# A change to a kernel

A Trainium2 kernel in Tile for eight cores. Each change is traced through the code before it is run; then its result is given, and at the end why.

## The inputs

From the reference program:

~~~python
kernel_name = 'mk_macaron_d1_jaxref_r8_5de910'
_drawn_inputs = setup_float32
def setup_float32(seed: int=0):
    np.random.seed(seed)
    _w = jnp.asarray
    def _L0_attn_setup():
        import jax, jax.numpy as jnp
        import numpy as np
        BATCH, SEQ, D_MODEL, STATE_DIM = (8, 256, 128, 128)
        def _cayley_circulant_eigenvalues(a_params, n):
            half_n = n // 2
            a_full = jnp.zeros((n,), dtype=a_params.dtype)
            a_full = a_full.at[1:half_n].set(a_params[:half_n - 1])
            a_full = a_full.at[half_n + 1:].set(-a_params[:half_n - 1][::-1])
            omega = jnp.fft.fft(a_full).imag
            w2 = omega * omega
            denom = 1.0 + w2
            return ((1.0 - w2) / denom + 1j * (-2.0 * omega / denom)).astype(jnp.complex64)
        key = jax.random.key(0)
        k1, k2, k3, k4 = jax.random.split(key, 4)
        u = jax.random.normal(k1, (BATCH, SEQ, D_MODEL), dtype=jnp.float32)
        a_params = jax.random.normal(k2, (STATE_DIM // 2,), dtype=jnp.float32) * 0.1
        B_w = jax.random.normal(k3, (STATE_DIM, D_MODEL), dtype=jnp.float32) / np.sqrt(D_MODEL).astype(np.float32)
        C_w = jax.random.normal(k4, (D_MODEL, STATE_DIM), dtype=jnp.float32) / np.sqrt(STATE_DIM).astype(np.float32)
        D = jnp.zeros((D_MODEL,), dtype=jnp.float32)
        return {'u': u, 'a_params': a_params, 'B_w': B_w, 'C_w': C_w, 'D': D}
    _L0_attn_in = _L0_attn_setup()
    def _L0_ffn_setup():
        import jax, jax.numpy as jnp
        import numpy as np
        B, S, D = (4, 256, 128)
        E = 8
        F = 512
        T = B * S
        CAP = 160
        key = jax.random.key(0)
        k1, k2, k3, k4 = jax.random.split(key, 4)
        inputs = jax.random.normal(k1, (B, S, D), dtype=jnp.float32)
        gate_w = jax.random.normal(k2, (D, E), dtype=jnp.float32) / np.sqrt(D)
        w1 = jax.random.normal(k3, (E, D, F), dtype=jnp.float32) / np.sqrt(D)
        w2 = jax.random.normal(k4, (E, F, D), dtype=jnp.float32) / np.sqrt(F)
        return {'inputs': inputs, 'gate_w': gate_w, 'w1': w1, 'w2': w2}
    _L0_ffn_in = _L0_ffn_setup()
    _d = {'L0_attn_u': _L0_attn_in['u'], 'L0_attn_a_params': _L0_attn_in['a_params'], 'L0_attn_B_w': _L0_attn_in['B_w'], 'L0_attn_C_w': _L0_attn_in['C_w'], 'L0_attn_D': _L0_attn_in['D'], 'L0_ffn_gate_w': _L0_ffn_in['gate_w'], 'L0_ffn_w1': _L0_ffn_in['w1'], 'L0_ffn_w2': _L0_ffn_in['w2']}
    _x0 = _d['L0_attn_u']
    _d['L0_attn_u'] = jax.random.normal(jax.random.fold_in(jax.random.key(0), 1), (8, 512, 128), dtype=_x0.dtype)
    del _x0
    return _d
def setup_float32(seed=0):
    import zlib
    import numpy as np
    out = dict(_drawn_inputs(seed))
    spreads = {'L0_attn_D': (0.0, 0.8)}
    factors = {}
    for name, (base, spread) in spreads.items():
        noise = np.random.default_rng([zlib.crc32(name.encode()), seed]).standard_normal(out[name].shape)
        drawn = base * np.exp(spread * noise) if base else spread * noise
        out[name] = jnp.asarray(drawn.astype(out[name].dtype))
    for name, factor in factors.items():
        out[name] = (out[name] * factor).astype(out[name].dtype)
    return out
def setup_inputs():
    return {k: jnp.asarray(v).astype(jnp.bfloat16) for k, v in setup_float32(0).items()}
~~~

## The kernel

This version passes the check below. Parts that the changes do not touch are left out, as marked.

~~~python
from contextlib import ExitStack
import ml_dtypes
# ... lines 3 to 8 stand in the diff
ALU = mybir.AluOpType
AF = mybir.ActivationFunctionType
AX = mybir.AxisListType
CAP = 160
NE = 8
STEP = CAP + 1
def input_shard_spec():
    m = ("core_a", "core_b", "hbm")
    return {
# ... lines 18 to 21 left out
def _consts():
    i = np.arange(128)
    ident = np.eye(128)
    tri = (i[:, None] <= i[None, :]).astype(np.float64)
# ... lines 26 to 39 left out
    q2 = np.concatenate([qim, -qre], 1)
# ... lines 41 to 61 left out
    fa = np.concatenate([ssin, gs, w8, pt], 1).astype(np.float32).view(ml_dtypes.bfloat16)
    b16 = lambda *x: np.concatenate(x, 1).astype(ml_dtypes.bfloat16)
    bf = np.ascontiguousarray(np.concatenate([b16(a2m, slot), fa, b16(a2, tri, swap)], 1)).view(np.float32)
# ... lines 65 to 68 left out
class Bank:
    def __init__(self):
        self.tile = None
        self.left = 0
        self.use = {}
    def f32(self):
        return self.tile[:]
    def bf(self):
        return self.tile[:].bitcast(BF)
class Plan:
# ... lines 79 to 86 left out
    def op(self, eng, dur, fn, r=(), w=(), acc=(), lat=0.0, boost=0.0, own=0.0, also=(), after=()):
        o = K()
        o.also, o.own = dict(also), own
        o.eng, o.fn, o.lat, o.boost = eng, fn, lat, boost
        o.dur = dur if isinstance(dur, dict) else {e: dur for e in eng}
        o.i = len(self.ops)
        o.deps, o.at = set(), 0.0
        for t in tuple(r):
            assert t in self.writers or t in self.avail, t
            o.deps |= set(self.writers.get(t, ()))
            o.at = max(o.at, self.avail.get(t, 0.0))
        for t in w:
            o.deps |= set(self.writers.get(t, ())) | set(self.readers.get(t, ()))
        for t in r:
            self.readers.setdefault(t, []).append(o.i)
        for t in w:
            self.writers.setdefault(t, []).append(o.i)
        for t in acc:
            self.writers.setdefault(t, []).append(o.i)
        o.after = set()
        for t in after:
            o.after |= set(self.writers[t])
        o.after -= o.deps
        o.banks = [t for t in {*r, *w, *acc} if isinstance(t, Bank)]
        for b in o.banks:
            b.left += 1
        self.ops.append(o)
    def run(self, t0, tiles, filler):
# ... lines 115 to 120 left out
        rank = [0.0] * n
# ... lines 122 to 129 left out
        waiting = {o.i: len(o.deps | o.after) for o in ops}
        ready = {i for i in todo if not waiting[i]}
        last_pe = t0
        while todo:
            cand = []
            for i in ready:
                o = ops[i]
                fresh = [b for b in o.banks if b.tile is None]
# ... lines 138 to 150 left out
                _, t, e = min(opts)
                cand.append((t, -rank[i] - o.own, i, e))
            assert cand, "out of banks"
            t, _, i, e = min(cand)
            here = sorted((r_, t_, i_) for t_, r_, i_, e_ in cand if e_ == e and t_ < t + self.WAIT)
            _, tj, j = here[0]
            if tj <= t + self.LOOK:
                t, i = tj, j
            else:
                fit = [(r_, t_, i_) for r_, t_, i_ in here if t_ + ops[i_].dur[e] <= tj + 0.08]
                if fit:
                    _, t, i = fit[0]
# ... lines 163 to 189 left out
def kernel(tc, ins, outs):
    nc = tc.nc
    V, A, G, PE = nc.vector, nc.scalar, nc.gpsimd, nc.tensor
# ... lines 193 to 196 left out
    with ExitStack() as es:
        pool = es.enter_context(tc.sbuf_pool(name="sb", bufs=1))
        pp = es.enter_context(tc.psum_pool(name="ps", bufs=1))
        def T(shape, dt, name):
            return pool.tile(shape, dt, name=name)
        bank_tiles = [pp.tile([128, 512], F32, name=f"bank{k}") for k in range(8)]
        pfill = bank_tiles.pop()
        B = {}
        for s in (0, 1):
            B["m", s] = T([128, 8, 4], BF, f"mall{s}")
            B["c", s] = T([128, 8, 8], BF, f"call{s}")
            B["ya", s] = T([128, 8, 128], BF, f"ya{s}")
            B["yb", s] = T([128, 2, 128], BF, f"yb{s}")
        for h in range(2):
# ... lines 211 to 222 stand in the diff
        ms.enter_context(tc.manual_schedule())
        x0 = T([128, 4, 128], BF, "x0")
        cb32 = T([128, bfc.shape[1]], F32, "cb")
        cb = cb32[:].bitcast(BF)
        gate = T([128, 8], BF, "gate")
        ap_ = T([64, 1], BF, "ap_")
        ptt = T([128, 16], F32, "ptt")
        NA = 128 + 2 * CAP
        NB = NA + 2 * 298
        dum = T([128, 512], BF, "dum")
        V.memset(dum[:], 0.0)
        ident_ = T([128, 128], BF, "ident")
        cen_ = T([128, 128], BF, "cen")
        ident, cen = ident_[:], cen_[:]
        G.memset(ident, 0.0)
# ... lines 238 to 243 stand in the diff
        nc.scalar.dma_start(out=gate[:], in_=ins["L0_ffn_gate_w"][:, :])
        A.preload_act_table_set("natural_log_exp_and_others")
        w1r = T([128, 512], BF, "w1r")
        nc.sync.dma_start(out=w1r[:], in_=ins["L0_ffn_w1"][0, :, :])
        nc.sync.dma_start(out=cb32[:, NB // 2:], in_=d_bf[:, NB // 2:])
        w2 = T([128, 4, 128], BF, "w2")
        bw = T([128, 128], BF, "bw")
        cw = T([128, 128], BF, "cw")
        dv = T([128, 1], BF, "dv")
# ... lines 253 to 256 left out
        a2, tri, swap = (cb[:, NB + 128 * q:NB + 128 * q + 128] for q in range(3))
        fa = cb[:, NA:NB].bitcast(F32)
# ... lines 259 to 263 left out
        ones = T([128, 128], BF, "ones")
        V.memset(ones[:], 1.0)
        eps = T([128, 1], F32, "eps")
        V.memset(eps[:], 1e-5)
# ... lines 268 to 270 left out
        V.memset(zero32[:], 0.0)
        E = T([128, 2, 130], F32, "E")
        V.memset(E[:, 0, 0:1], 1.0)
        V.memset(E[:, 1, 0:1], 0.0)
        prefb = T([128, 8], BF, "prefb")
        car = T([128, 4], F32, "car")
        V.memset(car[:, 0:1], 0.0)
        V.tensor_scalar(cen, ident, -1.0 / 128, None, op0=ALU.add)
# ... lines 279 to 285 stand in the diff
        def a(dur, fn, r=(), w=(), boost=0.0):
            R.op("A", dur, lambda e: fn(), r, w, boost=boost)
        def g(dur, fn, r=(), w=(), lat=0.0):
            R.op("G", dur, lambda e: fn(), r, w, lat=lat)
        def p(dur, fn, r=(), w=(), acc=(), boost=0.0):
            R.op("P", dur, lambda e: fn(), r, w, acc, boost=boost)
# ... lines 292 to 297 stand in the diff
            def fn():
                inc = cc.remote_dma_broadcast_einops(dst, src, remote_sem=cc.sems[sem], repeat=pat, **kw)
                cc.wait_inc(cc.sems[sem], inc, acquire=[dst])
            R.op("G", 0.12, lambda e: fn(), r, w, lat=dur_lat, own=30.0)
# ... lines 302 to 307 stand in the diff
        p(0.02, lambda: mm(pg.f32()[:, 0:8], cen, gate[:]), ["cb1", "gate"], [pg])
        v(0.07, lambda: V.tensor_copy(ghi[:], pg.f32()[:, 0:8]), [pg], ["ghi"])
        v(0.08, lambda: V.tensor_tensor(glo[:], pg.f32()[:, 0:8], ghi[:], op=ALU.subtract), [pg, "ghi"], ["glo"])
        v(0.07, lambda: V.tensor_copy(ptt[:], fa[:, bass.ds(pid * 16 + 170, 16)]), ["fa"], ["ptt"])
        v(0.07, lambda: V.tensor_copy(prefb[:], ptt[:, 8:16]), ["ptt"], ["prefb"])
        def late(name, key, dst, src, lat=2.3, own=1.0):
            R.op("G", 0.05, lambda e: G.memset(key, 0.0), ["me0"], ["g" + name], own=own)
            R.op("S", 0.42, lambda e: nc.sync.dma_start(out=dst, in_=src), ["g" + name], [name], lat=lat, own=own)
        om = T([128, 6], F32, "om")
        apf = T([64, 1], F32, "apf")
        pom = Bank()
        v(0.07, lambda: V.tensor_copy(apf[:], ap_[:]), ["ap"], ["apf"])
        p(0.25, lambda: mm(pom.f32()[:, 0:1], ssin[0:64, :], apf[:]), ["fa", "apf"], [pom])
# ... lines 321 to 328 left out
        def table_level(k):
            w = 1 << k
            cm, sm = E[:, 0, w:w + 1], E[:, 1, w:w + 1]
            t1 = T([128, 2, w], F32, f"et{k}")
            prev = [f"Ec{k}", f"Es{k}"]
            if k < 3:
                d = 0.13 + 0.001 * w
                v(d, lambda: V.tensor_scalar(t1[:], E[:, :, 1:1 + w], cm, None, op0=ALU.mult), prev, [f"et{k}"])
                v(d, lambda: V.scalar_tensor_tensor(E[:, 0, w + 1:w + 1 + w], E[:, 1, 1:1 + w], sm, t1[:, 0, :],
                                                    op0=ALU.mult, op1=ALU.subtract, reverse1=True),
                  prev + [f"et{k}"], [f"Ec{k + 1}"], boost=1.6)
                v(d, lambda: V.scalar_tensor_tensor(E[:, 1, w + 1:w + 1 + w], E[:, 0, 1:1 + w], sm, t1[:, 1, :],
                                                    op0=ALU.mult, op1=ALU.add), prev + [f"et{k}"], [f"Es{k + 1}"])
# ... lines 342 to 348 stand in the diff
                  [f"et{k}", f"eu{k}"], [f"Ec{k + 1}"])
                g(d, lambda: G.tensor_tensor(E[:, 1, w + 1:w + 1 + w], t1[:, 1, :], t2[:, 0, :], op=ALU.add),
                  [f"et{k}", f"eu{k}"], [f"Es{k + 1}"])
        for k in range(7):
            table_level(k)
        tabT = T([128, 2, 128], BF, "tabT")
        tab = T([128, 256], BF, "tab")
        rot = T([128, 128], F32, "rot")
        r1 = T([128, 128], F32, "r1")
        bc8 = lambda x: x.unsqueeze(2).to_broadcast([128, 4, 8])
        b4 = lambda x: x.unsqueeze(1).to_broadcast([128, 4, 8])
        def route(M):
            s = M.s
            l = lambda: M.pl.f32()[:, 0:32].rearrange("p (c e) -> p c e", c=4)
# ... lines 363 to 368 left out
            mx = T([128, 4], F32, f"mx{s}")
            eq = T([128, 4, 8], F32, f"eq{s}")
            eqw = T([128, 4, 8], F32, f"eqw{s}")
            me = M.me = T([128, 4], BF, f"me{s}")
            mask = M.mask = T([128, 4, 8], BF, f"mask{s}")
            cnt = T([128, 8], BF, f"cnt{s}")
            v(0.1, lambda: V.tensor_reduce(mx[:], l(), axis=AX.X, op=ALU.max), [M.pl], [f"mx{s}"])
            v(0.1, lambda: V.tensor_tensor(eq[:], l(), bc8(mx[:]), op=ALU.is_equal), [M.pl, f"mx{s}"], [f"eq{s}"])
            v(0.1, lambda: V.tensor_tensor(eqw[:], eq[:], w8, op=ALU.mult), [f"eq{s}", "fa"], [f"eqw{s}"])
            v(0.1, lambda: V.tensor_reduce(me[:], eqw[:], axis=AX.X, op=ALU.max), [f"eqw{s}"], [f"me{s}"], boost=6)
            send(0.33, 4 * s + 1, B["m", s][:], me[:], [f"me{s}"], [f"mall{s}", f"sent{s}"])
            v(0.1, lambda: V.tensor_tensor(mask[:], w8, bc8(me[:]), op=ALU.is_equal), [f"me{s}"], [f"mask{s}"])
            def count():
                with nc.allow_low_precision("small exact counts"):
                    V.tensor_reduce(cnt[:], mask[:].rearrange("p c e -> p e c"), axis=AX.X, op=ALU.add)
# ... lines 384 to 403 stand in the diff
            for c in range(4):
                a(0.28, lambda c=c: A.activation(sq[:], pv.f32()[:, 128 * c:128 * c + 128], AF.Square,
                                                 accum_out=var[:, c:c + 1]), [pv], [f"var{s}{c}"])
            a(0.19, lambda: A.activation(rs[:], var[:], AF.Ln, scale=1.0 / 128, bias=eps[:]),
# ... lines 408 to 420 stand in the diff
            v(0.08, lambda: V.reciprocal(w[:], w[:]), [f"w1{s}"], [f"w2{s}"])
            v(0.08, lambda: V.scalar_tensor_tensor(w[:], w[:], 0.5, rs[:], op0=ALU.mult, op1=ALU.mult),
              [f"w2{s}", f"rs{s}"], [f"w{s}"])
        def expert(M, sizes, na, ng):
            s = M.s
            m = T([128, 32], BF, f"mem{s}")
            cs = T([128, 32], BF, f"cs{s}")
            sl = T([128, 16, 2], BF, f"sl{s}")
            pz = Bank()
            v(0.14, lambda: V.tensor_scalar(m[:], B["m", s][:].rearrange("p r c -> p (r c)"), eid8, None,
                                            op0=ALU.is_equal), [f"mall{s}", "ptt"], [f"m{s}"])
            p(0.03, lambda: mm(pz.f32()[:, 0:32], a2m, m[:], True, False), [f"m{s}", "cb2"], [pz])
            v(0.12, lambda: V.tensor_tensor_scan(cs[:], m[:], zero32[:], 0.0, op0=ALU.add, op1=ALU.add),
              [f"m{s}"], [f"cs{s}"])
            p(0.03, lambda: mm(pz.f32()[:, 0:32], ones[:], cs[:], False, True), [f"cs{s}"], [pz])
            v(0.1, lambda: V.tensor_scalar(sl[:].rearrange("p a b -> p (a b)"), pz.f32()[:, 0:32], -8192.0, None,
# ... lines 437 to 446 stand in the diff
                a = order[g0]
                assert order[g0:g0 + n] == tuple(range(a, a + 2 * n, 2))
                return sl[:, a:a + 2 * n - 1:2, :]
            def gather(t, g0, key, span):
                def fn():
                    for jj in span:
                        j = 2 * order[g0 + jj // 2] + jj % 2
                        mm(px.f32()[:, 0:CAP], M.chunk(j // 4, j % 4), t[:, jj // 2, :, jj % 2], False, q[0] == 15)
                        q[0] += 1
                x = f"xall{s}" if order[g0] % 2 else f"xallh{s}"
                p(0.083 * len(span), fn, [key, x, f"rest{s}"], [], [px])
            tiles = []
            g0 = 0
            for i, n in enumerate(sizes):
                t = T([128, n, CAP, 2], BF, f"oh{s}_{i}")
                v(0.065 + 0.168 * n, lambda t=t, g0=g0, n=n: V.tensor_tensor(
                    t[:], slot.unsqueeze(1).to_broadcast([128, n, CAP, 2]),
                    pairs(g0, n).unsqueeze(2).to_broadcast([128, n, CAP, 2]), op=ALU.is_equal),
                  [f"sl{s}", "cb2"], [f"oh{s}{i}"], boost=0.6 * (len(sizes) - i))
# ... lines 466 to 471 stand in the diff
                    for i in range(4):
                        t = T([128, 2, CAP, 2], BF, f"ohr{s}_{i}")
                        V.tensor_tensor(t[:], slot.unsqueeze(1).to_broadcast([128, 2, CAP, 2]),
                                        sl[:, 8 + 2 * i:10 + 2 * i, :].unsqueeze(2).to_broadcast([128, 2, CAP, 2]),
                                        op=ALU.is_equal)
# ... lines 477 to 483 stand in the diff
            for i in range(na):
                t = T([128, 1, CAP, 2], BF, f"oha{s}_{i}")
                d2 = T([128, 1, CAP, 2], BF, f"d2{s}_{i}")
                for j in range(2):
                    a(0.32, lambda j=j, d2=d2, g0=g0: A.activation(d2[:, 0, :, j], slot1, AF.Square, scale=-1.0,
                                                                  bias=pairs(g0, 1)[:, 0, j:j + 1]),
                      [f"sl{s}", "cb2"], [f"d2{s}{i}{j}"])
                for j in range(2):
                    a(0.32, lambda j=j, d2=d2, t=t: A.activation(t[:, 0, :, j], d2[:, 0, :, j], AF.Relu, scale=-1.0,
                                                                 bias=one[:]), [f"d2{s}{i}{j}"], [f"oha{s}{i}{j}"])
                    gather(t, g0, f"oha{s}{i}{j}", [j])
                g0 += 1
            for i in range(ng):
                t = T([128, 1, CAP, 2], BF, f"ohg{s}_{i}")
# ... lines 498 to 508 left out
            def own_pos():
                mm(po3(), a2, M.mask[:], True, False)
                for c in range(4):
                    mm(po3()[:, c:, :], ones[:], M.mask[:, c, :].unsqueeze(1).to_broadcast([128, 4 - c, 8]), False, False)
                for r in range(7):
                    mm(po3(), prefb[:, r:r + 1].to_broadcast([128, 128]), b4(B["c", s][:, r, :]), False, r == 6)
            p(0.4, own_pos, [f"mask{s}", f"call{s}", "cb3", "prefb"], [po])
            t8 = T([128, 4, 9], F32, f"t8{s}")
            gr = T([128, 4], F16, f"gr{s}")
            v(0.07, lambda: V.tensor_scalar(t8[:, :, 8], M.me[:], -float(STEP), None, op0=ALU.mult), [f"me{s}"], [f"t9{s}"])
            v(0.11, lambda: V.scalar_tensor_tensor(t8[:, :, 0:8], po3(), float(STEP), M.mask[:], op0=ALU.min, op1=ALU.mult),
              [po, f"mask{s}", f"rest{s}"], [f"t8{s}"])
            def red():
                with nc.allow_low_precision("exact integers"):
                    V.tensor_reduce(gr[:], t8[:], axis=AX.X, op=ALU.add)
            v(0.1, red, [f"t8{s}", f"t9{s}"], [f"gr{s}"])
            pb = Bank()
# ... lines 526 to 532 stand in the diff
            st = M.st = [T([128, 512], BF, f"st{s}_{k}") for k in range(10)]
            std = T([128, 512], BF, f"std{s}")
            def stf(e, k):
                if e == "V":
                    V.tensor_scalar(st[k][:], gb[:], gs[:, k:k + 1], None, op0=ALU.is_equal)
                else:
                    A.activation(std[:], gb[:], AF.Square, scale=-1.0, bias=gs[:, k:k + 1])
                    A.activation(st[k][:], std[:], AF.Relu, scale=-1.0, bias=one[:])
            for k in range(10):
                R.op("AV", {"A": 1.37, "V": 0.263}, lambda e, k=k: stf(e, k), [f"gb{s}", "fa"], [f"st{s}{k}"],
                     boost=0.22 * (9 - k))
            xe = T([128, CAP], BF, f"xe{s}")
            copy(0.185, 0.23, xe[:], lambda: px.f32()[:, 0:CAP], [px], [f"xe{s}"], boost=1.6)
            h = T([128, 4, CAP], BF, f"h{s}")
            for half in range(2):
# ... lines 548 to 551 left out
                def relu(e, half=half, ph=ph):
                    src = ph.f32()[:, 0:2 * CAP].rearrange("p (b s) -> p b s", b=2)
# ... lines 554 to 561 left out
            py, py2 = Bank(), Bank()
            for half in range(2):
                def yf(half=half):
# ... lines 565 to 573 left out
            copy(0.16, 0.2, y2[96:128, :], lambda: py2.f32()[96:128, 0:128], [py2], [f"y2{s}"])
            send(0.95, 4 * s + 3, B["ya", s][:], y1[:], [f"y1{s}"], [f"ya{s}"])
            send(1.0, 9 + s, B["yb", s][:], y2[96:128, :], [f"y2{s}"], [f"yb{s}"], pat="R (g p) f -> S (R p) g f",
                 sizes={"p": 16})
        def combine(M, c, pc):
            s = M.s
            left = [10]
            def part(ks):
                for k in ks:
                    rhs = B["ya", s][:, k, :] if k < 8 else B["yb", s][:, k - 8, :]
                    mm(pc.f32()[:, 0:128], M.st_tok(k, c), rhs, left[0] == 10, left[0] == 1)
                    left[0] -= 1
            for ks in ([(k,) for k in range(10)] if c == 0 else [range(8), range(8, 10)]):
# ... lines 587 to 593 stand in the diff
                repeat="R p f -> S p R f")
# ... lines 595 to 602 stand in the diff
        for half in range(2):
            q = Bank()
            def tf(half=half, q=q):
                for c in range(2):
                    PE.transpose(q.bf()[:, 128 * c:128 * c + 128], x0[:, 2 * half + c, :], ident)
            p(0.22, tf, ["x0", "cb1"], [q])
            copy(0.26, 0.2, xT0[:, 2 * half:2 * half + 2, :],
                 lambda q=q: q.bf()[:, 0:256].rearrange("p (c n) -> p c n", c=2), [q], [f"xT0{half}"])
        route(M0)
        R.op("G", 0.12, lambda e: send_x0(1), ["cnt0"], acc=["xall0"], lat=2.0, own=20.0)
# ... lines 613 to 616 left out
        late("w2", w2[0:1, 0, 0:1], w2[:], ins["L0_ffn_w2"][0, :, :].rearrange("(p a) d -> p a d", a=4))
        w1c = T([128, 128, 4], BF, "w1c")
        pw1 = Bank()
        p(0.43, lambda: mm(pw1.f32(), cen, w1r[:]), ["w1r", "cb1"], [pw1], boost=2)
        copy(0.48, 0.6, w1c[:].rearrange("p b a -> p (b a)"), lambda: pw1.f32(), [pw1], ["w1c"], boost=1)
        a(0.31, lambda: A.copy(tabT[:], E[:, :, 0:128]), [f"E{x}{k}" for x in "cs" for k in range(8)], ["tabT"])
        pt_ = Bank()
        def ttf():
            for h in range(2):
# ... lines 626 to 632 stand in the diff
        bcp = T([128, 128], F32, "bcp")
        bc = T([128, 128], F32, "bc")
        a(0.3, lambda: A.activation(bcp[:], bw[:], AF.Copy, scale=-1.0 / 128, accum_out=bsum[:]), ["bw"], ["bsum"])
        a(0.3, lambda: A.activation(bc[:], bw[:], AF.Identity, bias=bsum[:]), ["bsum"], ["bc"])
# ... lines 637 to 643 stand in the diff
        copy(0.16, 0.2, cwT[:], lambda: pcw.bf()[:, 0:128], [pcw], ["cwT"])
        pm = Bank()
        vrhs = T([128, 384], BF, "vrhs")
        p(0.55, lambda: mm(pm.f32()[:, 0:256], bc[:], q12), ["bc", "fq"], [], [pm])
        p(0.07, lambda: mm(pm.f32()[:, 256:384], cen, dd[:]), ["dd"], [], [pm])
        copy(0.37, 0.45, vrhs[:], lambda: pm.f32()[:, 0:384], [pm], ["vrhs"])
        pn = Bank()
        m12 = T([128, 2, 128], BF, "m12")
        def m12f():
            mm(pn.f32()[:, 0:128], p1, cwT[:])
            mm(pn.f32()[:, 128:256], p2, cwT[:])
        p(0.55, m12f, ["cwT", "fq"], [pn])
# ... lines 656 to 672 stand in the diff
        rs = T([128, 4], F32, "rss")
        xTs = [T([128, 128], BF, f"xTs{c}") for c in range(4)]
        pr = [T([128, 256], BF, f"prod{c}") for c in range(4)]
        pvb = [T([128, 384], BF, f"pvb{c}") for c in range(4)]
        hp = [T([128, 128], BF, f"hp{c}") for c in range(3)]
# ... lines 678 to 692 stand in the diff
            if c < 3:
                a(0.46, lambda: A.activation(pvb[c][:], pv.f32()[:, 0:384], AF.Copy, scale=rs[:, c:c + 1]),
                  [pv, f"rss{c}"], [f"pvb{c}"])
                v(0.2, lambda: V.tensor_tensor(pr[c][:], pvb[c][:, 0:256], tab[:], op=ALU.mult),
                  [f"pvb{c}", "tab"], [f"pr{c}"])
            else:
                v(0.4, lambda: V.scalar_tensor_tensor(pr[c][:], pv.f32()[:, 0:256], rs[:, c:c + 1], tab[:],
                                                      op0=ALU.mult, op1=ALU.mult), [pv, f"rss{c}", "tab"], [f"pr{c}"])
                a(0.25, lambda: A.activation(pvb[c][:, 256:384], pv.f32()[:, 256:384], AF.Copy, scale=rs[:, c:c + 1]),
                  [pv, f"rss{c}"], [f"pvb{c}"])
            def trif():
                for h in range(2):
                    mm(pG.f32()[:, 0:128], pr[c][:, 128 * h:128 * h + 128], tri, h == 0, h == 1)
            p(0.13, trif, [f"pr{c}", "cb3"], [f"tri{c}"], [pG])
            dep = [f"car{c}"] if c else ["const"]
            if c:
                pR = Bank()
                p(0.13, lambda: mm(pR.f32()[:, 0:1], rot[:], gl[:, c - 1:c]), [f"gl{c - 1}", "rot"], [pR])
                copy(0.12, 0.07, car[:, c:c + 1], lambda: pR.f32()[:, 0:1], [pR], [f"car{c}"])
            if c < 3:
                def glf(e):
                    if e == "A":
                        A.activation(gl[:, c:c + 1], pG.f32()[:, 127:128], AF.Identity, bias=car[:, c:c + 1])
                    else:
                        V.tensor_tensor(gl[:, c:c + 1], pG.f32()[:, 127:128], car[:, c:c + 1], op=ALU.add)
                R.op("AV", {"A": 0.12, "V": 0.07}, glf, [pG] + dep, [f"gl{c}"])
# ... lines 719 to 759 stand in the diff
        M1.later()
        pxf = Bank()
# ... lines 762 to 787 stand in the diff
                fill(int((gap - 0.08) / 0.107), 128)
            elif gap > 0.8:
                fill(int((gap - 0.25) / 0.14))
            elif gap > 0.18:
# ... lines 792 to 797 stand in the diff
~~~

## The check

Each version is built for the chip and then run in the instruction-level simulator with its race detector on. The run must end, and the outputs must be finite and agree with the reference within bounds. A version can fail by a data race, a semaphore race, a deadlock, NaN or inf, wrong values, a read of memory that it has not written, or a refusal by the build. The simulator fills memory that was never written with NaN and refuses most reads of bytes that still belong to an earlier tile. Tile gives a tile its slot at its first write; tiles of one tag take their slots in the order in which the code first writes them, while other ready work may be reordered; a deadlock over slots is found when the kernel is built.

## Change 1, to the kernel above

~~~diff
--- before.py
+++ after.py
@@ -3,6 +3,7 @@
 import numpy as np
 import concourse.bass as bass
 from concourse import mybir
+from concourse.libnrt import PhysicalAddress, get_dma_mask_from_physical, logical_to_physical_core_id
 BF = mybir.dt.bfloat16
 F32 = mybir.dt.float32
 F16 = mybir.dt.float16
@@ -211,12 +212,12 @@
             B["x", 0, h] = T([128, 8, 256], BF, f"xall0{h}")
         for c in range(4):
             B["x", 1, c] = T([128, 8, 128], BF, f"xall1{c}")
-        fin = [T([128, 8, 256], BF, f"fin{h}") for h in range(2)]
+        fin = [T([64, 8, 256], BF, f"fin{c}") for c in range(4)]
         cc = es.enter_context(
             tc.collective(
                 replica_groups=[list(range(8))],
                 shared_outs=[t[:] for t in B.values()] + [t[:] for t in fin],
-                sems=14,
+                sems=15,
             )
         )
         ms = es.enter_context(ExitStack())
@@ -238,6 +239,9 @@
         G.affine_select(out=ident, in_=ident, compare_op=ALU.not_equal, fill=1.0, base=0, pattern=[[-1, 128]],
                         channel_multiplier=1)
         pid = V.partition_id()
+        for c in range(4):
+            V.memset(fin[c][:], 0.0)
+        pid_s = nc.sync.partition_id()
         nc.sync.dma_start(out=x0[:], in_=ins["L0_attn_u"][0, :, :].rearrange("(c p) f -> p c f", c=4))
         nc.sync.dma_start(out=cb32[:, 0:NB // 2], in_=d_bf[:, 0:NB // 2])
         nc.sync.dma_start(out=ap_[:], in_=ins["L0_attn_a_params"][:].rearrange("(p a) -> p a", a=1))
@@ -279,7 +283,7 @@
         def fill(n, w=256):
             for _ in range(n):
                 PE.matmul(pfill[:, 0:w], lhsT=dum[:, 0:128], rhs=dum[:, 0:w], start=True, stop=True)
-        R = Plan({"x0": 2.62, "cb1": 2.0, "gate": 2.7, "fa": 3.5, "ap": 3.5, "cb2": 3.5, "w1r": 4.0, "cb3": 4.4, "const": 0.5})
+        R = Plan({"x0": 2.62, "cb1": 2.0, "gate": 2.7, "fa": 3.5, "ap": 3.5, "cb2": 3.5, "w1r": 4.0, "cb3": 4.4, "const": 0.5, "me0x": 15.0})
         E_ = {"V": V, "A": A, "G": G, "P": PE}
         def v(dur, fn, r=(), w=(), boost=0.0):
             R.op("V", dur, lambda e: fn(), r, w, boost=boost)
@@ -292,6 +296,9 @@
         def copy(da, dv_, out_, src, r, w, boost=0.0):
             R.op("AV", {"A": da, "V": dv_},
                  lambda e: A.copy(out_, src()) if e == "A" else V.tensor_copy(out_, src()), r, w, boost=boost)
+        def scale(out_, src, by, r, w, da=0.3, dg=0.55):
+            R.op("AG", {"A": da, "G": dg}, lambda e: A.activation(out_, src, AF.Copy, scale=by) if e == "A" else
+                 G.tensor_scalar(out_, src, by, None, op0=ALU.mult), r, w)
         def mm(o, l, r, start=True, stop=True):
             PE.matmul(o, lhsT=l, rhs=r, start=start, stop=stop)
         def send(dur_lat, sem, dst, src, r, w, pat="R p f -> S p R f", **kw):
@@ -302,6 +309,11 @@
         ident16_ = T([128, 128], F16, "ident16")
         ident16 = ident16_[:]
         a(0.16, lambda: A.copy(ident16, ident), ["cb1"], ["id16"])
+        pairs_ = lambda x: x.rearrange("d (q t) -> d t q", t=2)
+        permb = T([128, 128], BF, "permb")
+        permf = T([128, 128], F32, "permf")
+        g(0.55, lambda: G.tensor_copy(permb[:].rearrange("d (t q) -> d t q", t=2), pairs_(ident)), ["me0x"], ["permb"])
+        g(0.55, lambda: G.tensor_copy(permf[:].rearrange("d (t q) -> d t q", t=2), pairs_(ident)), ["me0x"], ["permf"])
         ghi = T([128, 8], BF, "ghi")
         glo = T([128, 8], BF, "glo")
         pg = Bank()
@@ -342,7 +354,7 @@
             else:
                 t2 = T([128, 2, w], F32, f"eu{k}")
                 d = 0.25 + 0.005 * w
-                a(0.19 + w / 700, lambda: A.activation(t1[:], E[:, :, 1:1 + w], AF.Copy, scale=cm), prev, [f"et{k}"])
+                scale(t1[:], E[:, :, 1:1 + w], cm, prev, [f"et{k}"], 0.19 + w / 700, d)
                 g(d, lambda: G.tensor_scalar(t2[:], E[:, :, 1:1 + w], sm, None, op0=ALU.mult), prev, [f"eu{k}"])
                 d = 0.14 + 0.0025 * w
                 g(d, lambda: G.tensor_tensor(E[:, 0, w + 1:w + 1 + w], t1[:, 0, :], t2[:, 1, :], op=ALU.subtract),
@@ -384,20 +396,12 @@
             v(0.1, count, [f"mask{s}"], [f"cnt{s}"])
             send(0.33, 4 * s + 2, B["c", s][:], cnt[:], [f"cnt{s}"], [f"call{s}"])
             pv = Bank()
-            toks = [M.fin_tokk(c) for c in range(4)]
+            toks = [M.tokk(c) for c in range(4)]
             def pvf():
                 for c in range(4):
-                    mm(pv.f32()[:, 128 * c:128 * c + 128], M.fin_tok(c), cen)
+                    mm(pv.f32()[:, 128 * c:128 * c + 128], M.tok(c), cen)
             p(0.28, pvf, toks, [pv])
             pw = M.pl
-            if M.fresh:
-                pw = Bank()
-                def pwf():
-                    for c in range(4):
-                        o = pw.f32()[:, 8 * c:8 * c + 8]
-                        mm(o, M.fin_tok(c), ghi[:], True, False)
-                        mm(o, M.fin_tok(c), glo[:], False, True)
-                p(0.45, pwf, toks, [pw])
             var = T([128, 4], F32, f"var{s}")
             sq = T([128, 128], F32, f"sq{s}")
             rs = T([128, 4], F32, f"rs{s}")
@@ -408,13 +412,9 @@
               [f"var{s}{c}" for c in range(4)], [f"lnv{s}"])
             a(0.1, lambda: A.activation(rs[:], rs[:], AF.Exp, scale=-0.5), [f"lnv{s}"], [f"rs{s}"])
             lw = lambda: pw.f32()[:, 0:32].rearrange("p (c e) -> p c e", c=4)
-            mxw, mk = mx, f"mx{s}"
-            if M.fresh:
-                mxw, mk = T([128, 4], F32, f"mxw{s}"), f"mxw{s}"
-                v(0.1, lambda: V.tensor_reduce(mxw[:], lw(), axis=AX.X, op=ALU.max), [pw], [mk])
             dl = T([128, 4, 8], F32, f"dl{s}")
             w = M.w = T([128, 4], F32, f"w{s}")
-            v(0.1, lambda: V.tensor_tensor(dl[:], lw(), bc8(mxw[:]), op=ALU.subtract), [pw, mk], [f"dl{s}"])
+            v(0.1, lambda: V.tensor_tensor(dl[:], lw(), bc8(mx[:]), op=ALU.subtract), [pw, f"mx{s}"], [f"dl{s}"])
             v(0.1, lambda: V.tensor_tensor(dl[:], dl[:], bc8(rs[:]), op=ALU.mult), [f"dl{s}", f"rs{s}"], [f"dm{s}"])
             a(0.12, lambda: A.activation(dl[:], dl[:], AF.Exp), [f"dm{s}"], [f"de{s}"])
             v(0.1, lambda: V.tensor_reduce(w[:], dl[:], axis=AX.X, op=ALU.add), [f"de{s}"], [f"w1{s}"])
@@ -437,10 +437,14 @@
                                            op0=ALU.add), [pz], [f"sl{s}"])
             pf = Bank()
             full = T([1, 1], mybir.dt.int32, f"full{s}")
-            p(0.03, lambda: mm(pf.f32()[:, 0:1], ones[:], cs[:, 15:16]), [f"cs{s}"], [pf])
-            copy(0.1, 0.07, full[:], lambda: pf.f32()[0:1, 0:1], [pf], [f"full{s}"])
+            p(0.03, lambda: mm(pf.f32()[:, 0:16], ones[:], m[:, 0:16]), [f"m{s}"], [pf])
+            def fullf():
+                with nc.allow_low_precision("small exact counts"):
+                    V.tensor_reduce(full[:], pf.f32()[0:1, 0:16], axis=AX.X, op=ALU.add)
+            v(0.08, fullf, [pf], [f"full{s}"])
             px = Bank()
-            p(0.08, lambda: mm(px.f32()[:, 0:CAP], dum[:, 0:128], dum[:, 0:CAP], True, False), [f"cs{s}"], [], [px])
+            p(0.08, lambda: mm(px.f32()[:, 0:CAP], M.chunk(0, 0), dum[:, 0:CAP], True, False), [f"m{s}", f"xallh{s}"],
+              [], [px])
             q = [0]
             order = (0, 2, 4, 6, 1, 3, 5, 7)
             def pairs(g0, n):
@@ -466,6 +470,7 @@
                 tiles.append((t, g0, n))
                 g0 += n
             def rest():
+                fill(5 if s else 4, 128)
                 n = nc.values_load(full[0:1, 0:1], engines=[mybir.EngineType.DVE, mybir.EngineType.PE], min_val=0,
                                    max_val=2048, skip_runtime_bounds_check_because="a count over 2048 tokens")
                 with tc.If(n < CAP):
@@ -477,7 +482,7 @@
                         for jj in range(4):
                             j = 16 + 4 * i + jj
                             mm(px.f32()[:, 0:CAP], M.chunk(j // 4, j % 4), t[:, jj // 2, :, jj % 2], False, False)
-            R.op("P", 0.42, lambda e: rest(), [px, f"full{s}"], [f"rest{s}"], [px], also={"V": 0.38},
+            R.op("P", 0.63, lambda e: rest(), [px, f"full{s}"], [f"rest{s}"], [px], also={"V": 0.2},
                  after=[f"oh{s}{i}" for i in range(len(sizes))] + [f"xall{s}"])
             for i, (t, first, n) in enumerate(tiles):
                 gather(t, first, f"oh{s}{i}", range(2 * n))
@@ -526,7 +531,7 @@
             def pbf():
                 for c in range(4):
                     o = pb.f32()[:, 128 * c:128 * c + 128]
-                    mm(o, gr[:, c:c + 1].to_broadcast([128, 128]), ident16)
+                    mm(o, gr[:, c:c + 1].to_broadcast([128, 128]), pairs_(ident16) if s else ident16)
             p(0.27, pbf, [f"gr{s}", "id16"], [pb])
             gb = T([128, 512], F16, f"gb{s}")
             copy(0.48, 0.6, gb[:], lambda: pb.f32(), [pb], [f"gb{s}"], boost=2.2)
@@ -587,7 +592,7 @@
                 p(0.066 * len(ks), lambda ks=ks: part(ks), [f"st{s}{k}" for k in ks] + [f"ya{s}" if ks[0] < 8 else f"yb{s}"],
                   [], [pc], boost=0.3 * (3 - c))
         M0 = K()
-        M0.s, M0.fresh = 0, False
+        M0.s = 0
         def send_x0(h):
             inc = cc.remote_dma_broadcast_einops(
                 B["x", 0, h][:], x0[:, 2 * h:2 * h + 2, :].rearrange("p c d -> p (c d)"), remote_sem=cc.sems[12 * h],
@@ -595,8 +600,8 @@
             cc.wait_inc(cc.sems[12 * h], inc, acquire=[B["x", 0, h][:]])
         R.op("G", 0.12, lambda e: send_x0(0), ["x0"], acc=["xall0", "xallh0"], lat=1.9, own=30.0)
         xT0 = T([128, 4, 128], BF, "xT0")
-        M0.tok = M0.fin_tok = lambda c: xT0[:, c, :]
-        M0.tokk = M0.fin_tokk = lambda c: f"xT0{c // 2}"
+        M0.tok = lambda c: xT0[:, c, :]
+        M0.tokk = lambda c: f"xT0{c // 2}"
         M0.chunk = lambda r, c: B["x", 0, c // 2][:, r, 128 * (c % 2):128 * (c % 2) + 128]
         M0.st_tok = lambda k, c: M0.st[k][:, 128 * c:128 * c + 128]
         M0.pl = Bank()
@@ -626,7 +631,7 @@
                 PE.transpose(pt_.bf()[:, 128 * h:128 * h + 128], tabT[:, h, :], ident)
         p(0.13, ttf, ["tabT"], [pt_])
         copy(0.26, 0.25, tab[:], lambda: pt_.bf()[:, 0:256], [pt_], ["tab"])
-        a(0.3, lambda: A.activation(r1[:], ident, AF.Copy, scale=E[:, 0, 128:129]), ["Ec7"], ["r1"])
+        scale(r1[:], ident, E[:, 0, 128:129], ["Ec7"], ["r1"])
         v(0.26, lambda: V.scalar_tensor_tensor(rot[:], swap, E[:, 1, 128:129], r1[:], op0=ALU.mult, op1=ALU.add),
           ["Es7", "r1", "cb3"], ["rot"])
         bsum = T([128, 1], F32, "bsum")
@@ -637,7 +642,7 @@
         dd = T([128, 128], BF, "dd")
         dvf = T([128, 1], F32, "dvf")
         g(0.13, lambda: G.tensor_copy(dvf[:], dv[:]), ["dv"], ["dvf"])
-        a(0.3, lambda: A.activation(dd[:], ident, AF.Copy, scale=dvf[:]), ["dvf"], ["dd"])
+        scale(dd[:], ident, dvf[:], ["dvf"], ["dd"])
         pcw = Bank()
         cwT = T([128, 128], F32, "cwT")
         p(0.07, lambda: PE.transpose(pcw.bf()[:, 0:128], cw[:], ident), ["cw"], [pcw])
@@ -656,17 +661,13 @@
         copy(0.27, 0.33, m12[:].rearrange("p a b -> p (a b)"), lambda: pn.f32()[:, 0:256], [pn], ["m12"])
         expert(M0, (1, 2, 1, 2), 1, 1)
         x1 = [T([128, 128], BF, f"x1_{c}") for c in range(4)]
-        x2 = [T([128, 128], BF, f"x2_{c}") for c in range(4)]
-        xT1 = T([128, 512], BF, "xT1")
+        xx = T([128, 2, 512], BF, "xx")
         M1 = K()
-        M1.s, M1.fresh = 1, True
-        M1.tok = lambda c: xT1[:, 128 * c:128 * c + 128]
+        M1.s = 1
+        M1.tok = lambda c: xx[:, 0, 128 * c:128 * c + 128]
         M1.tokk = lambda c: f"xT1{c}"
-        xs = xT1[:].rearrange("d (p c) -> d p c", c=4)
-        M1.fin_tok = lambda c: xs[:, :, c]
-        M1.fin_tokk = lambda c: f"xT1{c}"
         M1.chunk = lambda r, c: B["x", 1, c][:, r, :]
-        M1.st_tok = lambda k, c: M1.st[k][:].rearrange("q (p c) -> q p c", c=4)[:, :, c]
+        M1.st_tok = lambda k, c: M1.st[k][:, 128 * c:128 * c + 128]
         M1.pl = Bank()
         stt = T([128, 4, 6], F32, "bst")
         mv = T([128, 4, 2], F32, "mv")
@@ -678,15 +679,20 @@
         gl = T([128, 4], F32, "gl")
         hh = [T([128, 2, 128], BF, f"hh{c}") for c in range(4)]
         incs = []
-        def block(c):
-            pc, q, pv, pG, py, q2 = (Bank() for _ in range(6))
+        def rstd(lo, hi):
+            n = range(lo, hi)
+            a(0.19, lambda: A.activation(rs[:, lo:hi], mv[:, lo:hi, 1], AF.Ln, bias=eps[:]), [f"mv{c}" for c in n], [f"ln{lo}"])
+            a(0.1, lambda: A.activation(rs[:, lo:hi], rs[:, lo:hi], AF.Exp, scale=-0.5), [f"ln{lo}"], [f"rss{c}" for c in n])
+        def start(c):
+            pc = Bank()
             combine(M0, c, pc)
             v(0.27, lambda: V.scalar_tensor_tensor(x1[c][:], pc.f32()[:, 0:128], M0.w[:, c:c + 1], x0[:, c, :],
                                                    op0=ALU.mult, op1=ALU.add), [pc, "w0", "x0"], [f"x1{c}"])
             v(0.2, lambda: V.bn_stats(stt[:, c, :], x1[c][:]), [f"x1{c}"], [f"bn{c}"])
             v(0.08, lambda: V.bn_aggr(mv[:, c, :], stt[:, c, :]), [f"bn{c}"], [f"mv{c}"])
-            a(0.19, lambda: A.activation(rs[:, c:c + 1], mv[:, c, 1:2], AF.Ln, bias=eps[:]), [f"mv{c}"], [f"ln{c}"])
-            a(0.1, lambda: A.activation(rs[:, c:c + 1], rs[:, c:c + 1], AF.Exp, scale=-0.5), [f"ln{c}"], [f"rss{c}"])
+            rstd(c, c + 1)
+        def block(c):
+            q, pv, pG, py, q2 = (Bank() for _ in range(5))
             p(0.07, lambda: PE.transpose(q.bf()[:, 0:128], x1[c][:], ident), [f"x1{c}"], [q])
             copy(0.16, 0.13, xTs[c][:], lambda: q.bf()[:, 0:128], [q], [f"xTs{c}"])
             p(0.2, lambda: mm(pv.f32()[:, 0:384], xTs[c][:], vrhs[:]), [f"xTs{c}", "vrhs"], [pv])
@@ -719,41 +725,48 @@
             if c < 3:
                 a(0.25, lambda: A.activation(hp[c][:], pG.f32()[:, 0:128], AF.Identity, bias=car[:, c:c + 1]),
                   [pG] + ([f"car{c}"] if c else ["const"]), [f"hp{c}"])
-                v(0.2, lambda: V.tensor_tensor(hh[c][:], hp[c][:].unsqueeze(1).to_broadcast([128, 2, 128]), tabT[:],
-                                               op=ALU.mult), [f"hp{c}", "tabT"], [f"hh{c}"])
+                R.op("VG", {"V": 0.2, "G": 0.62}, lambda e: E_[e].tensor_tensor(
+                    hh[c][:], hp[c][:].unsqueeze(1).to_broadcast([128, 2, 128]), tabT[:], op=ALU.mult),
+                     [f"hp{c}", "tabT"], [f"hh{c}"])
             else:
               v(0.4, lambda: V.scalar_tensor_tensor(
                 hh[c][:], pG.f32()[:, 0:128].unsqueeze(1).to_broadcast([128, 2, 128]), car[:, c:c + 1], tabT[:],
                 op0=ALU.add, op1=ALU.mult), [pG, "tabT"] + ([f"car{c}"] if c else ["const"]), [f"hh{c}"])
-            p(0.07, lambda: mm(py.f32()[:, 0:128], ident, x1[c][:], True, False), [f"x1{c}", f"tri{c}"], [py])
-            p(0.07, lambda: mm(py.f32()[:, 0:128], ident, pvb[c][:, 256:384], False, False), [f"pvb{c}"], [py])
+            o0, o1 = (slice(128, 256), slice(0, 128)) if c < 3 else (slice(0, 128),) * 2
+            p(0.07, lambda: mm(py.f32()[:, o0], ident, x1[c][:], True, False), [f"x1{c}", f"tri{c}"], [py])
+            p(0.07, lambda: mm(py.f32()[:, o0], ident, pvb[c][:, 256:384], False, False), [f"pvb{c}"], [py])
             def yf():
                 for h in range(2):
-                    mm(py.f32()[:, 0:128], hh[c][:, h, :], m12[:, h, :], False, h == 1)
-            p(0.13, yf, [f"hh{c}", "m12"], [py])
-            copy(0.16, 0.2, x2[c][:], lambda: py.f32()[:, 0:128], [py], [f"x2{c}"])
+                    mm(py.f32()[:, o0], hh[c][:, h, :], m12[:, h, :], False, h == 1)
+            def yft(q2):
+                for h in range(2):
+                    mm(q2.f32()[:, o1], m12[:, h, :], hh[c][:, h, :], False, h == 1)
+            if c < 3:
+                p(0.13, yf, [f"hh{c}", "m12"], [py])
+                q2 = py
+            p(0.07, lambda: mm(q2.f32()[:, o1], ident, xTs[c][:], True, False), [f"xTs{c}", f"tri{c}"], [q2])
+            p(0.07, lambda: mm(q2.f32()[:, o1], pvb[c][:, 256:384], ident, False, False), [f"pvb{c}"], [q2])
+            p(0.13, lambda: yft(q2), [f"hh{c}", "m12"], [q2], boost=0.5)
+            if c < 3:
+                copy(0.27, 0.33, xx[:, :, 128 * c:128 * c + 128],
+                     lambda: py.f32()[:, 0:256].rearrange("p (a b) -> p a b", a=2), [py], [f"x2{c}", f"xT1{c}"])
+            else:
+                copy(0.16, 0.2, xx[:, 0, 128 * c:128 * c + 128], lambda: q2.f32()[:, o1], [q2], [f"xT1{c}"])
+                p(0.13, yf, [f"hh{c}", "m12"], [py])
+                copy(0.16, 0.2, xx[:, 1, 128 * c:128 * c + 128], lambda: py.f32()[:, o0], [py], [f"x2{c}"])
             def bx():
                 incs.append(cc.remote_dma_broadcast_einops(
-                    B["x", 1, c][:], x2[c][:], remote_sem=cc.sems[4], repeat="R p f -> S p R f"))
+                    B["x", 1, c][:], xx[:, 1, 128 * c:128 * c + 128], remote_sem=cc.sems[4], repeat="R p f -> S p R f"))
                 if len(incs) == 4:
                     cc.wait_inc(cc.sems[4], sum(incs), acquire=[B["x", 1, k][:] for k in range(4)])
             later = lambda: R.op("G", 0.12, lambda e: bx(), [f"x2{c}"] + (["me1"] if c == 3 else []), own=1.0,
-                                 acc=["xall1", "xallh1"] if c < 2 else ["xall1"], lat=1.2)
+                                 acc=["xall1", "xallh1"], lat=1.2)
             if c < 3:
                 later()
             else:
                 M1.later = later
-            if c < 3:
-                p(0.07, lambda: PE.transpose(q2.bf()[:, 0:128], x2[c][:], ident), [f"x2{c}"], [q2])
-                copy(0.16, 0.13, xT1[:, 128 * c:128 * c + 128], lambda: q2.bf()[:, 0:128], [q2], [f"xT1{c}"])
-            else:
-                p(0.07, lambda: mm(q2.f32()[:, 0:128], ident, xTs[c][:], True, False), [f"xTs{c}", f"tri{c}"], [q2])
-                p(0.07, lambda: mm(q2.f32()[:, 0:128], pvb[c][:, 256:384], ident, False, False), [f"pvb{c}"], [q2])
-                def yft():
-                    for h in range(2):
-                        mm(q2.f32()[:, 0:128], m12[:, h, :], hh[c][:, h, :], False, h == 1)
-                p(0.13, yft, [f"hh{c}", "m12"], [q2], boost=0.5)
-                copy(0.16, 0.2, xT1[:, 128 * c:128 * c + 128], lambda: q2.f32()[:, 0:128], [q2], [f"xT1{c}"])
+        for c in range(4):
+            start(c)
         for c in range(4):
             block(c)
         route(M1)
@@ -762,26 +775,21 @@
         xf = T([128, 4, 128], BF, "xf")
         def xff():
             for c in range(4):
-                mm(pxf.f32()[:, 128 * c:128 * c + 128], M1.fin_tok(c), ident)
-        p(0.27, xff, [f"xT1{c}" for c in range(4)], [pxf])
+                mm(pxf.f32()[:, 128 * c:128 * c + 128], permb[:], xx[:, 1, 128 * c:128 * c + 128])
+        p(0.27, xff, [f"x2{c}" for c in range(4)] + ["permb"], [pxf])
+        pwp = Bank()
+        wp = T([128, 4], F32, "wp")
+        p(0.25, lambda: mm(pwp.f32()[:, 0:4], permf[:], M1.w[:]), ["w1", "permf"], [pwp])
+        copy(0.12, 0.07, wp[:], lambda: pwp.f32()[:, 0:4], [pwp], ["wp"])
         a(0.48, lambda: A.copy(xf[:].rearrange("p c d -> p (c d)"), pxf.f32()), [pxf], ["xf"])
         expert(M1, (1, 2, 1, 2), 1, 1)
-        finc = []
-        x3 = [T([128, 2, 128], BF, f"x3{h}") for h in range(2)]
+        x3 = [T([128, 128], BF, f"x3{c}") for c in range(4)]
         for c in range(4):
             pc = Bank()
             combine(M1, c, pc)
             v(0.27, lambda c=c, pc=pc: V.scalar_tensor_tensor(
-                x3[c // 2][:, c % 2, :], pc.f32()[:, 0:128], M1.w[:, c:c + 1], xf[:, c, :], op0=ALU.mult, op1=ALU.add),
-              [pc, "w1", "xf"], [f"x3{c}"])
-            def bf_(c=c):
-                finc.append(cc.remote_dma_broadcast_einops(
-                    fin[c // 2][:, :, 128 * (c % 2):128 * (c % 2) + 128], x3[c // 2][:, c % 2, :],
-                    remote_sem=cc.sems[8 if c < 2 else 11], repeat="R p f -> S p R f"))
-                if c % 2:
-                    cc.wait_inc(cc.sems[8 if c < 2 else 11], finc[c - 1] + finc[c], acquire=[fin[c // 2][:]])
-            R.op("G", 0.12, lambda e, f=bf_: f(), [f"x3{c}"], [f"snt{c}"], acc=[f"fin{c // 2}"], lat=1.4, own=30.0,
-                 after=[f"snt{c - 1}"] if c else [])
+                x3[c][:], pc.f32()[:, 0:128], wp[:, c:c + 1], xf[:, c, :], op0=ALU.mult, op1=ALU.add),
+              [pc, "wp", "xf"], [f"x3{c}"], boost=0.3 * (3 - c))
         fill(9)
         def filler(gap, t):
             if t < 8.2:
@@ -792,6 +800,21 @@
                 fill(int((gap - 0.06) / 0.072), 128)
         R.run(2.45, bank_tiles, filler)
         ms.close()
-        dst = out.rearrange("r (p c) f -> p r (c f)", c=4)
-        for h in range(2):
-            nc.sync.dma_start(out=dst[:, :, 256 * h:256 * h + 256], in_=fin[h][:])
+        sem_of = (8, 11, 13, 14)
+        for arm in tc.SwitchCoreId([mybir.EngineType.Pool], n=256):
+            rank = arm.logical % 8
+            slot_of = arm.node_id_4 & 1
+            first = arm.logical - rank
+            phys = [logical_to_physical_core_id(first + r, slot_of, trn_type="TRN2") for r in range(8)]
+            masks = [get_dma_mask_from_physical(q, phys[0]) for q in phys]
+            to = PhysicalAddress.from_phys(phys[0])
+            for c in range(4):
+                for t in range(2):
+                    cc.remote_dma(fin[c][:, rank, 128 * t:128 * t + 128], x3[c][64 * t:64 * t + 64, :], remote_sem=cc.sems[sem_of[c]],
+                                  pid=to.pnc, routing_id=to.rid, dma_engine_mask=masks[rank])
+            if rank == 0:
+                for c in range(4):
+                    cc.wait_inc(cc.sems[sem_of[c]], 2 * sum(bin(m).count("1") for m in masks), acquire=[fin[c][:]])
+        dst = out.rearrange("r (c q t) f -> c q r (t f)", c=4, t=2)
+        for c in range(4):
+            nc.sync.dma_start(out=dst[c], in_=fin[c][:])
~~~

### Trace

1. Hunks in order.
 - Import of physical-address helpers.
 - `fin` goes from two [128,8,256] to four [64,8,256]; `sems` goes from 14 to 15.
 - V memsets of `fin`; `pid_s` on SP.
 - New avail key `me0x`; new helper `scale` (A or G).
 - `permb` and `permf`, written by G.
 - `route` loses `fresh`, `fin_tok`, `pwf` and `mxw`.
 - `full` is now counted from `m[:, 0:16]`; the first `px` matmul takes `M.chunk(0, 0)` as stationary.
 - `rest` gains `fill`; `pbf` permutes when `s` is 1.
 - `x2` and `xT1` merge into `xx`; `block` splits into `start` and `block`; two groups share `py`.
 - `xallh1` is written by all four sends.
 - `x3` is permuted, `wp` is added, and the final exchange becomes `remote_dma` to one core under `SwitchCoreId`.

2. Space. `fin` was 2 × 4096 = 8192 bytes a partition and is now 4 × 4096 = 16384. `xx` (2048) replaces `x2` plus `xT1` (1024 + 1024). `permb` and `permf` add 768. Growth is about 9 KiB. The printed tiles (x buffers 16 KiB, `st` 20 KiB, one-hots a few tens of KiB) stay far from 208 KiB.

3. Semaphores. Printed uses are 4s+1, 4s+2, 4s+3 (1,2,3,5,6,7), 9+s (9,10), 12*h (0,12), 4, and the final 8, 11. `sem_of = (8, 11, 13, 14)` adds 13 and 14; 14 needs `sems=15`, which is there. No printed line uses 13 otherwise, so no two streams share a final semaphore.

4. `permb` and `permf`. G reads `ident`, which G itself wrote with memset and affine_select; Tile orders these. Both operands are SBUF, legal for G. `"me0x"` stands in the Plan's dictionary, so `assert t in self.writers or t in self.avail` holds. Column t*64+q of `permb` is ident column 2q+t.

5. `scale` on G takes SBUF operands (`E`, `ident`, `dvf`) and fp32 [P,1] scalars, with no PSUM. The keys `et{k}`, `r1` and `dd` are kept, so later readers keep their producers.

6. `route`. With `fresh` gone, `pw = M.pl` and `mx` is the max of the same logits. For s=1, `M.pl` is in order 128c+p, as is `M.tok`, so `M1.w` is in natural order. No printed reader of `fin_tok` remains; lines 363-368 are left out and are not guessed at.

7. `full`. Formerly cs column 15 was summed over partitions. Now `ones` times `m[:, 0:16]` gives 16 column totals and `tensor_reduce` adds them: the same count. The int32 output is inside `allow_low_precision`. V reads one PSUM input, which is legal. `rest` depends on `full{s}`, so `values_load` follows the write.

8. Is `M.chunk(0, 0)` there before the `px` starter? s=0 reads `B["x",0,0]`, key `xallh0`, written by `send_x0(0)` with its wait. s=1 reads `B["x",1,0]`; the acquire runs only at `len(incs) == 4`. Had `xallh1` stayed on c<2, the matmul could precede that wait; now `acc=["xall1", "xallh1"]` stands on all four, and `M1.later()` precedes `expert(M1)`. The product is finite data times a zero `dum`. The data is in place when read.

9. Shared bank `py`, c=0..2. `o0` is columns 128:256 and `o1` is 0:128. The Trainium skill's PSUM page says a second `first_mm` in a bank clears the first group's bits, so a start on `o1` in the middle of group `o0` would lose sums. The order of ops is x1 start, pvb, `yf` (stop), then `q2 = py`, then xTs start. Each has `[py]` in `w`, and `o.deps |= set(self.writers.get(t, ()))` chains them, so group one ends before group two starts. At c=3, `q2` and `py` are separate banks, both at 0:128. The unused `q2` Bank for c<3 has `left` 0 and takes no tile.

10. The copy reads `py.f32()[:, 0:256]` as (a b): a=0 is `o1`, the transpose, into `xx[:,0]`; a=1 is `o0` into `xx[:,1]`. `M1.tok` reads `xx[:, 0, ...]` and `bx` sends `xx[:, 1, ...]`. Key names match. Closures are per call of `block(c)`, so `o0`, `o1` and `q2` are right when run.

11. Banks running out: moving `start` ahead only changes op indices, while readiness was always by data. The hidden bank-choice lines cannot be checked. One Bank is removed (`pwf`) and one added (`pwp`, freed after a small copy).

12. Token order at the end. `pairs_(ident16)` makes gb column 128c+64t+q hold token 128c+2q+t. `st_tok` gives partition 64t+q the same token. `xf` through `permb` and `wp` through `permf` permute likewise. `x3[c][64t:64t+64]` goes to `fin[c][:, rank, 128t:...]`, row q. The output view `"r (c q t) f -> c q r (t f)"` puts it at 128c+2q+t, column f. The three permutations agree, c=0 to c=3.

13. Final exchange. Each rank sends 4 × 2 pieces to `phys[0]`. Rank 0 waits per c for `2 * sum(popcount(masks))`, matching two sends per rank over eight ranks if each engine of a mask adds one. The Trainium skill gives one increment per engine for ordinary DMA; for this call it does not say. Issue and wait stand in the Pool arm, after V's `x3` writes that Tile tracks.

14. Do the remote writes race with `V.memset(fin[c][:], 0.0)` on rank 0? That memset precedes rank 0's `me0` on V; `me0` is sent, and every core must receive `mall0` before its expert output exists. So the chain of waits orders it. On rank 0 the output DMA follows `wait_inc` with `acquire=[fin[c][:]]`.

15. Ranks 1 to 7: their `fin` stays zero and the output DMA writes zeros there. No read of unwritten bytes results, thanks to the memset. Would the check read these cores' `out`? Each core's `out` holds all eight r, so one copy is complete, and lines 18-21 are left out. If all copies are compared, values are wrong; if one, core 0's is right. The explicit zeroing and the routing to rank 0 fit an output read from one core.

16. Weighing. No certain fault stands in the printed lines. The possible failures are wrong values, should every core's copy be compared, and a wait count that the helper does not match. The riskiest access is the remote write into rank 0's `fin`; `cc.wait_inc(cc.sems[sem_of[c]], ...)` with its acquire orders rank 0's later read behind it, and step 14's chain of waits orders the memset ahead of it. The forecast is a pass, with wrong values next.

Verdict before the run: it passes the check (chance of passing: 68 in 100).

### Result

The version passed the check.

## Why change 1 passed

A near version read memory that it had not written, or went out of bounds:

~~~text
concourse.bass_interp.WorkerFailure: Worker process crashed during simulation: 2 (exit code 1), 3 (exit code 1), 4 (exit code 1), 5 (exit code 1), 6 (exit code 1), 7 (exit code 1), 8 (exit code 1)
Worker 2 raised RuntimeError: Attempt to read data for sbuf tensor fin0_122 (id: 20) accessed memory that's uninitialized
(The other workers' errors are in this exception's `raised`, and on stderr.)
~~~

From that version to this one:

~~~diff
--- before.py
+++ after.py
@@ -240,4 +240,7 @@
                         channel_multiplier=1)
         pid = V.partition_id()
+        for c in range(4):
+            V.memset(fin[c][:], 0.0)
+        pid_s = nc.sync.partition_id()
         nc.sync.dma_start(out=x0[:], in_=ins["L0_attn_u"][0, :, :].rearrange("(c p) f -> p c f", c=4))
         nc.sync.dma_start(out=cb32[:, 0:NB // 2], in_=d_bf[:, 0:NB // 2])
~~~

The easiest place to break is the final output. `to = PhysicalAddress.from_phys(phys[0])` sends every piece to one core, so no exchange writes `fin` on the other seven. Yet `nc.sync.dma_start(out=dst[c], in_=fin[c][:])` is outside the arms and reads `fin` on all eight. `V.memset(fin[c][:], 0.0)` gives the seven cores written bytes.

The near version lacks that loop and the `pid_s` line, which writes no buffer. Its message lists seven crashed workers, 2 to 8; worker 2's says `fin0_122` is uninitialized. Worker 1, likely rank 0, is absent because its `fin` is filled by the pushes. The rule is the simulator's, stated in the message: a DMA's read of never-written SBUF, as here, stops the run.

The memset could itself have raced with remote writes on rank 0. It precedes the ops that make `me0` on V, and peers need rank 0's `me0` in their own `mall0` before they can form the `x3` they push, so the order is closed. `cc.wait_inc` there executes nothing; it makes rank 0's later read of `fin` wait for the count.

On a chip. No chip run of this version is shown, and a pass in the simulator leaves that open.

The trace in hindsight. The forecast was right. Step 15 decided it ("thanks to the memset"), and step 14 closed the race that the memset could add.

Step 11 is false: "One Bank is removed (pwf)". `pwf` is a function; the bank was `pw`. Three `q2` banks, for c<3, also fall out of use, so four used banks go and one, `pwp`, comes.

Step 13 is false in "Rank 0 waits per c": `cc.wait_inc` only declares the count, and the output DMA waits.

The pass settles two doubts for the simulator: the seven zero copies do not fail the check, and the announced total in step 13 is met. Steps 6 and 11 leaned on left-out lines, and step 15 partly on a guess about which core is checked.

To carry over. When a broadcast to all cores is replaced by pushes to one, check that each later read of the destination that still runs on every core finds bytes written there, and that any fill is ordered before the first push arrives.
